# Per-engine turn tables for interleaving the batches, and the padded width of the shared augmented feature buffer of layer 1

A Trainium2 kernel in raw Bass, reviewed for correctness before it was run.

## The reference

~~~python
import numpy as np
import jax
import jax.numpy as jnp
def _softmax(x, axis=-1):
    return jax.nn.softmax(x, axis=axis)
def _gelu(x):
    return jax.nn.gelu(x, approximate=True)
def _silu(x):
    return jax.nn.silu(x)
def _sigmoid(x):
    return jax.nn.sigmoid(x)
def _layernorm(x, axis=-1, eps=1e-5):
    m = jnp.mean(x, axis=axis, keepdims=True)
    v = jnp.var(x, axis=axis, keepdims=True)
    return (x - m) / jnp.sqrt(v + eps)
def _scatter_add(tgt, idx, src, axis=0):
    return tgt.at[idx].add(src)
def _segment_sum(src, seg, n):
    return jax.ops.segment_sum(src, seg, n)
kernel_name = 'mk_adj_preln_d4_adj_256_7150a2'
def setup_inputs(seed: int = 0):
    np.random.seed(seed)
    _w = jnp.asarray
    def _rec_inputs():
        import jax
        import jax.numpy as jnp
        _gk = jax.random.key(seed)
        x = -0.0005207 + 1.001 * jax.random.normal(jax.random.fold_in(_gk, 1), (32, 512, 256), jnp.float32)
        _w = (1.0 + jnp.arange(512, dtype=jnp.float32)) ** -0.5
        _w = _w / _w.mean()
        _pij = jnp.clip(0.015625 * _w[:, None] * _w[None, :], 0.0, 1.0)
        _a = jax.random.uniform(jax.random.fold_in(_gk, 2), (512, 512)) < _pij
        adj = _a.astype(jnp.int32)
        return x, adj
    x, adj = _rec_inputs()
    def _L0_gnn_setup():
        import jax, jax.numpy as jnp
        import numpy as np
        B, N, IN_F = (8, 1024, 256)
        N_H, D_F = (4, 64)
        NEG_SLOPE = 0.2
        key = jax.random.key(seed)
        k1, k2, k3, k4 = jax.random.split(key, 4)
        h = jax.random.normal(k1, (B, N, IN_F), dtype=jnp.float32)
        adj = jax.random.randint(k2, (N, N), 0, 2, dtype=jnp.int32)
        W = jax.random.normal(k3, (IN_F, N_H * D_F), dtype=jnp.float32) * IN_F ** (-0.5)
        a = jax.random.normal(k4, (N_H, 2 * D_F), dtype=jnp.float32) * D_F ** (-0.5)
        return {'h': h, 'adj': adj, 'W': W, 'a': a}
    _L0_gnn_all = _L0_gnn_setup()
    _L0_gnn_in = {k: v for k, v in _L0_gnn_all.items() if k in ('W', 'a', )}
    del _L0_gnn_all
    def _L1_gnn_setup():
        import jax, jax.numpy as jnp
        import numpy as np
        ALPHA = 0.2
        NEG_INF = -9000000000000000.0
        def _gat(inp, adj_mask, W, a):
            h = jnp.matmul(inp, W)
            F_ = h.shape[-1]
            f1 = jnp.matmul(h, a[:F_, 0])
            f2 = jnp.matmul(h, a[F_:, 0])
            e = jax.nn.leaky_relu(f1[:, :, None] + f2[:, None, :], ALPHA)
            if adj_mask is not None:
                e = jnp.where(adj_mask[None, :, :] > 0, e, NEG_INF)
            att = jax.nn.softmax(e, axis=2)
            h_prime = jnp.einsum('bij,bjf->bif', att, h)
            return jax.nn.elu(h_prime)
        key = jax.random.key(seed)
        ks = jax.random.split(key, 10)
        B, N, Fin, H, O = (16, 1024, 256, 512, 256)
        def xavier(k, shape):
            fan_in, fan_out = (shape[0], shape[-1])
            bound = 1.414 * np.sqrt(6.0 / (fan_in + fan_out))
            return jax.random.uniform(k, shape, jnp.float32, -bound, bound)
        return {'x': jax.random.normal(ks[0], (B, N, Fin), jnp.float32), 'adj': jax.random.randint(ks[1], (N, N), 0, 2, jnp.int32), 'mlp1_w': xavier(ks[2], (Fin, H)), 'mlp1_b': jnp.zeros((H,), jnp.float32), 'mlp2_w': xavier(ks[3], (H, O)), 'mlp2_b': jnp.zeros((O,), jnp.float32), 'W_fc': xavier(ks[4], (H, H)), 'a_fc': xavier(ks[5], (2 * H, 1)), 'W_hand': xavier(ks[6], (O, O)), 'a_hand': xavier(ks[7], (2 * O, 1))}
    _L1_gnn_all = _L1_gnn_setup()
    _L1_gnn_in = {k: v for k, v in _L1_gnn_all.items() if k in ('mlp1_w', 'mlp1_b', 'mlp2_w', 'mlp2_b', 'W_fc', 'a_fc', 'W_hand', 'a_hand', )}
    del _L1_gnn_all
    def _L2_gnn_setup():
        import jax, jax.numpy as jnp
        import numpy as np
        LEAKY_ALPHA = 0.2
        key = jax.random.key(seed)
        k1, k2, k3, k4 = jax.random.split(key, 4)
        B, N, Fin, Fout = (8, 2048, 256, 256)
        h = jax.random.normal(k1, (B, N, Fin), dtype=jnp.float32)
        adj = jax.random.randint(k2, (N, N), 0, 2, dtype=jnp.int32)
        W = jax.random.normal(k3, (Fin, Fout), dtype=jnp.float32) * (1.414 * (6.0 / (Fin + Fout)) ** 0.5)
        a = jax.random.normal(k4, (2 * Fout, 1), dtype=jnp.float32) * (1.414 * (6.0 / (2 * Fout + 1)) ** 0.5)
        return {'h': h, 'adj': adj, 'W': W, 'a': a}
    _L2_gnn_all = _L2_gnn_setup()
    _L2_gnn_in = {k: v for k, v in _L2_gnn_all.items() if k in ('W', 'a', )}
    del _L2_gnn_all
    def _L3_gnn_setup():
        import jax, jax.numpy as jnp
        import numpy as np
        IN_F = 256
        OUT_F = 256
        ALPHA = 0.01
        NEG_INF = -1000000000.0
        key = jax.random.key(seed)
        k_inp, k_adj, k_W, k_a = jax.random.split(key, 4)
        inp = jax.random.normal(k_inp, (8, 2048, IN_F), dtype=jnp.float32)
        adj = jax.random.randint(k_adj, (2048, 2048), 0, 2, dtype=jnp.int32)
        gain = 1.414
        lim_W = gain * np.sqrt(6.0 / (IN_F + OUT_F))
        W = jax.random.uniform(k_W, (IN_F, OUT_F), minval=-lim_W, maxval=lim_W, dtype=jnp.float32)
        lim_a = gain * np.sqrt(6.0 / (2 * OUT_F + 1))
        a = jax.random.uniform(k_a, (2 * OUT_F, 1), minval=-lim_a, maxval=lim_a, dtype=jnp.float32)
        return {'inp': inp, 'adj': adj, 'W': W, 'a': a}
    _L3_gnn_all = _L3_gnn_setup()
    _L3_gnn_in = {k: v for k, v in _L3_gnn_all.items() if k in ('W', 'a', )}
    del _L3_gnn_all
    return {
        "x": x,
        "adj": adj,
        "L0_gnn_W": _L0_gnn_in["W"],
        "L0_gnn_a": _L0_gnn_in["a"],
        "L1_gnn_mlp1_w": _L1_gnn_in["mlp1_w"],
        "L1_gnn_mlp1_b": _L1_gnn_in["mlp1_b"],
        "L1_gnn_mlp2_w": _L1_gnn_in["mlp2_w"],
        "L1_gnn_mlp2_b": _L1_gnn_in["mlp2_b"],
        "L1_gnn_W_fc": _L1_gnn_in["W_fc"],
        "L1_gnn_a_fc": _L1_gnn_in["a_fc"],
        "L1_gnn_W_hand": _L1_gnn_in["W_hand"],
        "L1_gnn_a_hand": _L1_gnn_in["a_hand"],
        "L2_gnn_W": _L2_gnn_in["W"],
        "L2_gnn_a": _L2_gnn_in["a"],
        "L3_gnn_W": _L3_gnn_in["W"],
        "L3_gnn_a": _L3_gnn_in["a"],
    }
def reference(x, adj, L0_gnn_W, L0_gnn_a, L1_gnn_mlp1_w, L1_gnn_mlp1_b, L1_gnn_mlp2_w, L1_gnn_mlp2_b, L1_gnn_W_fc, L1_gnn_a_fc, L1_gnn_W_hand, L1_gnn_a_hand, L2_gnn_W, L2_gnn_a, L3_gnn_W, L3_gnn_a):
    import jax
    import jax.numpy as jnp
    def _L0_gnn_ref(h, adj, W, a):
        import jax, jax.numpy as jnp
        import numpy as np
        B, N, IN_F = (8, 1024, 256)
        N_H, D_F = (4, 64)
        NEG_SLOPE = 0.2
        Wh = (h @ W).reshape(h.shape[0], h.shape[1], N_H, D_F)
        a_src, a_dst = (a[:, :D_F], a[:, D_F:])
        s_src = jnp.einsum('bnhd,hd->bnh', Wh, a_src)
        s_dst = jnp.einsum('bnhd,hd->bnh', Wh, a_dst)
        e = s_src[:, :, None, :] + s_dst[:, None, :, :]
        e = jnp.where(e > 0, e, NEG_SLOPE * e)
        mask = (adj != 0)[None, :, :, None]
        e = jnp.where(mask, e, -jnp.inf)
        alpha = jax.nn.softmax(e, axis=2)
        alpha = jnp.nan_to_num(alpha, nan=0.0)
        h_out = jnp.einsum('bijh,bjhd->bihd', alpha, Wh)
        h_out = h_out.reshape(h.shape[0], h.shape[1], N_H * D_F)
        return jax.nn.elu(h_out)
    def _L1_gnn_ref(x, adj, mlp1_w, mlp1_b, mlp2_w, mlp2_b, W_fc, a_fc, W_hand, a_hand):
        import jax, jax.numpy as jnp
        import numpy as np
        ALPHA = 0.2
        NEG_INF = -9000000000000000.0
        def _gat(inp, adj_mask, W, a):
            h = jnp.matmul(inp, W)
            F_ = h.shape[-1]
            f1 = jnp.matmul(h, a[:F_, 0])
            f2 = jnp.matmul(h, a[F_:, 0])
            e = jax.nn.leaky_relu(f1[:, :, None] + f2[:, None, :], ALPHA)
            if adj_mask is not None:
                e = jnp.where(adj_mask[None, :, :] > 0, e, NEG_INF)
            att = jax.nn.softmax(e, axis=2)
            h_prime = jnp.einsum('bij,bjf->bif', att, h)
            return jax.nn.elu(h_prime)
        out = jax.nn.relu(jnp.matmul(x, mlp1_w) + mlp1_b)
        residual = out
        out = _gat(jax.nn.relu(out), None, W_fc, a_fc)
        out = jax.nn.elu(out) + residual
        out = jax.nn.relu(jnp.matmul(out, mlp2_w) + mlp2_b)
        residual = out
        out = _gat(jax.nn.relu(out), adj, W_hand, a_hand)
        out = jax.nn.elu(out) + residual
        return jax.nn.relu(out)
    def _L2_gnn_ref(h, adj, W, a):
        import jax, jax.numpy as jnp
        import numpy as np
        LEAKY_ALPHA = 0.2
        Fout = W.shape[1]
        Wh = jnp.einsum('bnf,fo->bno', h, W)
        a1 = a[:Fout, 0]
        a2 = a[Fout:, 0]
        s_i = Wh @ a1
        s_j = Wh @ a2
        e = jax.nn.leaky_relu(s_i[:, :, None] + s_j[:, None, :], negative_slope=LEAKY_ALPHA)
        N = Wh.shape[1]
        mask = (adj > 0) | jnp.eye(N, dtype=bool)
        e = jnp.where(mask[None, :, :], e, -jnp.inf)
        attention = jax.nn.softmax(e, axis=-1)
        attention = jnp.nan_to_num(attention, nan=0.0)
        h_prime = jnp.einsum('bij,bjo->bio', attention, Wh)
        return jax.nn.elu(h_prime)
    def _L3_gnn_ref(inp, adj, W, a):
        import jax, jax.numpy as jnp
        import numpy as np
        IN_F = 256
        OUT_F = 256
        ALPHA = 0.01
        NEG_INF = -1000000000.0
        h = jnp.matmul(inp, W)
        a1 = a[:OUT_F, 0]
        a2 = a[OUT_F:, 0]
        e_src = jnp.einsum('bnf,f->bn', h, a1)
        e_dst = jnp.einsum('bnf,f->bn', h, a2)
        e = jax.nn.leaky_relu(e_src[:, :, None] + e_dst[:, None, :], negative_slope=ALPHA)
        e = jnp.where(adj[None, :, :] == 0, NEG_INF, e)
        attention = jax.nn.softmax(e, axis=-1)
        h_prime = jnp.matmul(attention, h)
        return jax.nn.relu(h_prime)
    h = jnp.maximum(_layernorm(x, axis=-1), 0.0)
    x = x + _L0_gnn_ref(h, adj, L0_gnn_W, L0_gnn_a)
    h = jnp.maximum(_layernorm(x, axis=-1), 0.0)
    x = x + _L1_gnn_ref(h, adj, L1_gnn_mlp1_w, L1_gnn_mlp1_b, L1_gnn_mlp2_w, L1_gnn_mlp2_b, L1_gnn_W_fc, L1_gnn_a_fc, L1_gnn_W_hand, L1_gnn_a_hand)
    h = jnp.maximum(_layernorm(x, axis=-1), 0.0)
    x = x + _L2_gnn_ref(h, adj, L2_gnn_W, L2_gnn_a)
    h = jnp.maximum(_layernorm(x, axis=-1), 0.0)
    x = x + _L3_gnn_ref(h, adj, L3_gnn_W, L3_gnn_a)
    return x
_drawn_inputs = setup_inputs
def setup_inputs(seed=0):
    import zlib
    import numpy as np
    out = dict(_drawn_inputs(seed))
    spreads = {'L1_gnn_mlp1_b': (0.0, 0.1), 'L1_gnn_mlp2_b': (0.0, 0.1)}
    factors = {'L1_gnn_a_hand': 3.073}
    for name, (base, spread) in spreads.items():
        noise = np.random.default_rng([zlib.crc32(name.encode()), seed]).standard_normal(out[name].shape)
        drawn = base * np.exp(spread * noise) if base else spread * noise
        out[name] = jnp.asarray(drawn.astype(out[name].dtype))
    for name, factor in factors.items():
        out[name] = (out[name] * factor).astype(out[name].dtype)
    return out
~~~

## The kernel before

This version deadlocked:

~~~text
DeadlockException: Deadlock detected!
simulate(): machine quiescent with 5 timeline(s) still parked — deadlock:
  core 0 I-452: parked on SemWait { wait: SyncWait { sync_type: semaphore, id: 97, ant_name: Some("barrier_Pool_Activation_PE_DVE_SP_release"), wait_mode: sem_ge_imm, wait_value: Some(1), wait_reg: None }, receive_overhead_ns: 4 }
  core 0 I-454: parked on SemWait { wait: SyncWait { sync_type: semaphore, id: 97, ant_name: Some("barrier_Pool_Activation_PE_DVE_SP_release"), wait_mode: sem_ge_imm, wait_value: Some(1), wait_reg: None }, receive_overhead_ns: 12 }
  core 0 I-456: parked on SemWait { wait: SyncWait { sync_type: semaphore, id: 97, ant_name: Some("barrier_Pool_Activation_PE_DVE_SP_release"), wait_mode: sem_ge_imm, wait_value: Some(1), wait_reg: None }, receive_overhead_ns: 11 }
  core 0 I-460: parked on SemWait { wait: SyncWait { sync_type: semaphore, id: 96, ant_name: Some("barrier_Pool_Activation_PE_DVE_SP_gather"), wait_mode: sem_ge_imm, wait_value: Some(4), wait_reg: None }, receive_overhead_ns: 8 }
  core 0 I-85: parked on SemWait { wait: SyncWait { sync_type: semaphore, id: 209, ant_name: Some("xout0"), wait_mode: sem_ge_imm, wait_value: Some(128), wait_reg: None }, receive_overhead_ns: 0 }
  Core 0: SP is stuck at I-85 (EventSemaphore, just after kernel.py:207): xout0 (Sem209) is 0 and must be >= 128. Nothing found on this core adds to it.
[cut]
~~~

Parts that the change does not touch are left out, as marked.

~~~python
from contextlib import ExitStack
import concourse.bass as bass
from concourse import mybir
ALU = mybir.AluOpType
ACT = mybir.ActivationFunctionType
F32 = mybir.dt.float32
F32R = mybir.dt.float32r
I32 = mybir.dt.int32
U8 = mybir.dt.uint8
AXX = mybir.AxisListType.X
B, N, F = 32, 512, 256
NBLK = 4
PTILES = 5
TINY = 1e-37
EPS = 1e-5
SHIFT = 30.0
LANES = 3
RINGS = ((0, 1, 2), (3, 4, 5), (6, 7))
XSLOTS = 4
PARTS2 = ("hi", "lo")
SHARED = {
    "stat": (4, 4, 2), "ve": (4,), "rs": (4,), "hn": (4, 4), "hT": (4, 2), "hThi": (4, 2), "hTlo": (4, 2),
    "h": (5, 4), "raw": (5, 4), "sc": (5, 5), "TM": (5,), "E": (5, 3), "row": (8,),
    "P": (8, 4), "hw": (3, 4), "att": (3, 4), "den": (3, 4, 2), "hs": (2, 2), "S": (2,), "Sb": (2,),
}
ONCE = {
    "rowc": (1,), "hw0": (4,), "att0": (4, 4), "den0": (4, 2), "y0": (4,), "e0": (4, 2), "x0": (4, 2),
    "m1": (4,), "m1a": (4,), "o1hi": (4,), "o1lo": (4,), "hs2": (4,), "hA": (4,), "hAlo": (4,), "hB": (4,), "hBlo": (4,),
    "Phi": (4,), "Plo": (4,), "attf": (8,), "rDf": (4,),
    "ef": (8, 2), "mf": (8,), "ef2": (8,), "zf": (8,), "zT": (4,), "o2": (4,), "o2hi": (4,), "o2lo": (4,),
    "m2": (2,), "m2a": (2,), "o3hi": (2,), "o3lo": (2,), "r3": (2,), "r3c": (2,),
    "yh": (4,), "yh2": (4,), "eh": (4,), "mh": (4,), "eh2": (4,), "gh": (4,), "xh": (4, 2),
    "e2": (4, 2), "x2": (4, 2), "y3": (4,), "x3": (4, 2),
}
USES = (
    [("hT0", k, "hTlo", (0, k)) for k in range(2)] + [("h0", i, "raw", (0, i)) for i in range(4)]
    + [("TM0", 0, "sc", (0, 1)), ("row", 0, "P", (0, 3))]
    + [u for h in range(4) for u in (
        ([("row", h + 1, "P", (h + 1, 3))] if h < 3 else []) + [("att0", h, "y0", (h,))])]
    + [("hT1", k, "hTlo", (1, k)) for k in range(2)] + [("m1", i, "m1a", (i,)) for i in range(4)]
    + [("h1", i, "hAlo", (i,)) for i in range(4)]
    + [("TM1", 0, "sc", (1, 1)), ("hs2", 0, "hBlo", (0,)), ("row", 4, "rowc", (0,))]
    + [("hs2", i, "hBlo", (i,)) for i in range(1, 4)]
    + [("attf", q, "ef", (q, 1)) for q in range(8)] + [("zT", k, "o2", (k,)) for k in range(4)]
    + [("m2", 0, "m2a", (0,)), ("m2", 1, "m2a", (1,)), ("S", 0, "Sb", (0,))]
    + [("r3", i, "r3c", (i,)) for i in range(2)]
    + [("h2", i, "raw", (2, i)) for i in range(4)] + [("TM2", 0, "sc", (2, 1)), ("row", 5, "P", (5, 3))]
    + [("att0b", i, "yh", (i,)) for i in range(4)]
    + [("hT2", k, "hTlo", (2, k)) for k in range(2)] + [("h3", i, "raw", (3, i)) for i in range(4)]
    + [("TM3", 0, "sc", (3, 1)), ("row", 6, "P", (6, 3))] + [("att1b", i, "e2", (i, 1)) for i in range(4)]
    + [("hT3", k, "hTlo", (3, k)) for k in range(2)] + [("S", 1, "Sb", (1,))]
    + [("h4", i, "raw", (4, i)) for i in range(4)]
    + [("TM4", 0, "sc", (4, 1)), ("row", 7, "P", (7, 3))] + [("att2b", i, "y3", (i,)) for i in range(4)]
)
USE_AT = {(name, i): n for n, (name, i, _, _) in enumerate(USES)}
TURNS = {"pe": ("", "", ""), "dve": ("", "", ""), "act": ("", "", ""), "pool": ("", "", ""), "sp": ("", "", "")}
FIRST, ENDS = 3, 4
def in_turns(batch, turns, loading):
    going, loads = {}, loading()
    def go(b):
        if 0 <= b < B:
            if b not in going:
                going[b] = batch(b)
            next(going[b], None)
    start, cycle, end = turns
    for c in start:
        if c == "w":
            next(loads, None)
        else:
            go(int(c))
    for t in range(FIRST, B - ENDS):
        for c in cycle:
            go(t - int(c))
    for c in end:
        go(B - 1 - int(c))
    for left in [loads] + list(going.values()):
        for _ in left:
            pass
class Waits:
    def __init__(self, e):
        self.e, self.seen = e, {}
    def wait_ge(self, sem, value):
        if value > self.seen.get(sem.name, 0):
            self.seen[sem.name] = value
            self.e.wait_ge(sem, value)
def build(nc, x_d, adj_d, L0_W, L0_a, m1_w, m1_b, m2_w, m2_b, fc_w, fc_a, ha_w, ha_a, L2_W, L2_a, L3_W, L3_a, out_d):
    ctx = ExitStack()
    with ctx:
        def sb(name, shape, dt=F32):
            return ctx.enter_context(nc.sbuf_tensor(name, shape, dt))
        def new_sem(name):
            return ctx.enter_context(nc.semaphore(name))
        bank = [ctx.enter_context(nc.psum_tensor(f"bank{i}", [128, 512], F32)) for i in range(8)]
        identr = sb("identr", [128, 128], F32R)
        ident = identr[:, :].bitcast(F32)
        kshift = sb("kshift", [128, 1])
        kshift2 = sb("kshift2", [128, 1])
        minus1 = sb("minus1", [128, 1])
        mhalf = sb("mhalf", [128, NBLK])
        maskT = {k: sb(f"mask_{k}", [128, NBLK, N], U8) for k in ("ne", "gt", "self")}
        empty = {k: sb(f"empty_{k}", [128, NBLK]) for k in ("ne", "gt")}
        b1 = sb("b1", [128, 4])
        b2 = sb("b2", [128, 2])
        def weights(name, kb, fo, nq):
            return {"hi": sb(name + "_hi", [128, kb, fo + nq], F32R),
                    "lo": sb(name + "_lo", [128, kb, fo + nq], F32R), "kb": kb, "fo": fo, "nq": nq}
        W0 = weights("w0", 2, 256, 8)
        WM1 = weights("wm1", 2, 512, 0)
        WFC = weights("wfc", 4, 512, 2)
        WM2 = weights("wm2", 4, 256, 0)
        WHA = weights("wha", 2, 256, 2)
        W2 = weights("w2", 2, 256, 2)
        W3 = weights("w3", 2, 256, 2)
        xs = [sb(f"x{i}", [128, NBLK, F]) for i in range(XSLOTS)]
        R = [sb(f"R{s}", [128, PTILES, N]) for s in range(LANES)]
        Z = [sb(f"Z{s}", [128, 2080]) for s in range(LANES)]
        raw = [Z[s][:, 0:1056].rearrange("p (b n) -> p b n", n=264) for s in range(LANES)]
        hns = [Z[s][:, 0:1024].rearrange("p (b n) -> p b n", n=256) for s in range(LANES)]
        ends = [Z[s][:, 1056:2080] for s in range(LANES)]
        hT = [{p: sb(f"hT{s}{p}", [128, 2, N], F32R) for p in PARTS2} for s in range(LANES)]
        hws = [sb(f"hw{s}", [128, NBLK, 264]) for s in range(LANES)]
        hvs = [hws[s].rearrange("p b (h n) -> p b h n", n=66) for s in range(LANES)]
        rowt = [sb(f"rowt{s}", [128, N]) for s in range(LANES)]
        O1 = sb("O1", [128, 4, N])
        HA = {p: sb(f"HA{p}", [128, NBLK, F + 1], F32R) for p in PARTS2}
        HB = [{p: hT[s][p].rearrange("p k (h n) -> p (k h) n", n=F) for p in PARTS2} for s in range(LANES)]
        r3b = [[rowt[s][:, :].rearrange("p (i n) -> p i n", n=F), R[s][:, 4, :].rearrange("p (i n) -> p i n", n=F)]
               for s in range(LANES)]
        oT = {p: sb(f"oT{p}", [128, 4, N], F32R) for p in PARTS2}
        NH = 4
        sm = [{
            "st": sb(f"st{s}", [128, NBLK, 6]), "mv": sb(f"mv{s}", [128, NBLK, 2]),
            "ve": sb(f"ve{s}", [128, NBLK]), "rs": sb(f"rs{s}", [128, NBLK]),
            "tm": sb(f"tm{s}", [128, NH]),
            "T": sb(f"T{s}", [128, NH]), "A": sb(f"A{s}", [128, 3, NH, NBLK]),
            "E": sb(f"E{s}", [128, 3, NH, NBLK]),
            "D": sb(f"D{s}", [128, NH, NBLK]), "rD": sb(f"rD{s}", [128, NH, NBLK]),
            "hs": sb(f"hs{s}", [128, 2]), "hsr": sb(f"hsr{s}", [128, 2, 2], F32R),
            "Sb": sb(f"Sb{s}", [128, F]),
        } for s in range(LANES)]
        sems = {k: [new_sem(f"{k}_{s}") for s in range(LANES)] for k in SHARED}
        sems.update({k: [new_sem(k)] for k in ONCE})
        xin = [new_sem(f"xin{i}") for i in range(XSLOTS)]
        xout = [new_sem(f"xout{i}") for i in range(XSLOTS)]
        s_const, s_id, s_bias, s_az, s_mrow, s_mT, s_mEa, s_mEv, s_self, s_empty = (new_sem(n) for n in (
            "const", "ident", "bias", "az", "mrow", "mT", "mEa", "mEv", "self", "empty"))
        s_zero, s_whi, s_wlo0, s_wlo, s_wT, s_wTe, s_wA, s_wAl = (new_sem(n) for n in (
            "zero", "whi", "wlo0", "wlo", "wT", "wTe", "wA", "wAl"))
        s_wl = [new_sem(f"wl{n}") for n in range(7)]
        s_al = [new_sem(f"al{n}") for n in range(7)]
        s_adj = [new_sem(f"adj{n}") for n in range(2)]
        def up(kind, b):
            return sems[kind][b % LANES if kind in SHARED else 0]
        def at(kind, b, *i):
            shape = SHARED[kind] if kind in SHARED else ONCE[kind]
            n = b // LANES if kind in SHARED else b
            for k, size in zip(i, shape, strict=True):
                n = n * size + k
            return up(kind, b), n + 1
        def f32(ap):
            return ap.bitcast(F32)
        def bank_no(b, name, i=0):
            ring = RINGS[b % LANES]
            return ring[(b // LANES * len(USES) + USE_AT[name, i]) % len(ring)]
        def bank_of(b, name, i=0):
            return bank[bank_no(b, name, i)]
        def freed(b, name, i=0):
            ring = RINGS[b % LANES]
            n = b // LANES * len(USES) + USE_AT[name, i] - len(ring)
            if n < 0:
                return (s_wAl, 16) if b % LANES == 2 else (s_id, 1)
            _, _, kind, k = USES[n % len(USES)]
            return at(kind, n // len(USES) * LANES + b % LANES, *k)
        x_v = x_d.rearrange("n (p b) f -> n p b f", b=NBLK)
        o_v = out_d.rearrange("n (p b) f -> n p b f", b=NBLK)
        adj_v = adj_d.rearrange("(p b) j -> p b j", b=NBLK)
        x3 = xs[3].rearrange("p b f -> p (b f)")
        id_st, wT, a_flat = x3[:, 512:640], rowt[1], x3[:, 640:676]
        adj_st = R[0][:, 0:4, :].bitcast(I32)
        mrow = {"ne": R[1][:, 0:4, :], "gt": R[2][:, 0:4, :]}
        tiles0 = [R[1][:, 4, :], Z[2][:, 0:1024], O1.rearrange("p b n -> p (b n)"), Z[2][:, 1056:2080],
                  R[2][:, 4, :], rowt[2], x3[:, 0:512]]
        LOADS = [(W0, L0_W, "heads", a_flat[:, 0:16]), (WM1, m1_w, None, None), (WFC, fc_w, fc_a, a_flat[:, 16:24]),
                 (WM2, m2_w, None, None), (WHA, ha_w, ha_a, a_flat[:, 24:28]), (W2, L2_W, L2_a, a_flat[:, 28:32]),
                 (W3, L3_W, L3_a, a_flat[:, 32:36])]
        K_BEFORE = [sum(w["kb"] for w, _, _, _ in LOADS[:n]) for n in range(8)]
        staged = [t[:, 0:w["kb"] * w["fo"]].rearrange("p (k n) -> p k n", n=w["fo"])
                  for t, (w, _, _, _) in zip(tiles0, LOADS, strict=True)]
        a_st = [None if a is None else a.rearrange("p (k q) -> p k q", q=w["nq"]) for w, _, _, a in LOADS]
        GROUPS = [(0, (0, 1))] + [(2, (k,)) for k in range(4)] + [(n, (0, 1)) for n in (4, 5, 6)]
        def load_weights(e, n):
            wt, w_d, _, _ = LOADS[n]
            e.dma_start(staged[n], w_d.rearrange("(k p) n -> p k n", p=128)).then_inc(s_wl[n], 16)
        def load_scores(e, w, n):
# ... lines 195 to 309 left out
        def vector_group(e, w, g):
# ... lines 311 to 317 left out
            w.wait_ge(s_wAl, 2 * g + 1)
            e.tensor_tensor(wt["lo"][:, cols, fo:fo + nq], src, f32(wt["hi"][:, cols, fo:fo + nq]),
                            ALU.subtract).then_inc(s_wAl)
            yield
        def vector_rows(e, w, k):
            op = ALU.not_equal if k == "ne" else ALU.is_gt
            for half in range(2):
                cols = slice(2 * half, 2 * half + 2)
                w.wait_ge(s_adj[half], 16)
                e.tensor_scalar(mrow[k][:, cols, :], adj_st[:, cols, :], 0.0, None, op).then_inc(s_mrow)
                yield
        def vector_masks(e, w, k):
# ... lines 330 to 334 left out
        def vector_empty(e, w, n, k):
            w.wait_ge(s_mrow, 2 * n + 2)
            e.tensor_reduce(empty[k][:, :], mrow[k], AXX, ALU.max).then_inc(s_empty)
            w.wait_ge(s_empty, 2 * n + 1)
            e.tensor_scalar(empty[k][:, :], empty[k][:, :], -1.0, 1.0, ALU.mult, ALU.add).then_inc(s_empty)
            yield
        def vector_loads(e, w):
            yield from entry(e, w, 0)
            for k in range(2):
                w.wait_ge(s_whi, k + 1)
                e.tensor_tensor(W0["lo"][:, k, 0:256], staged[0][:, k, :], f32(W0["hi"][:, k, 0:256]),
                                ALU.subtract).then_inc(s_wlo0)
                yield
# ... lines 348 to 369 left out
        def gpsimd_lo(e, w, n):
            wt = LOADS[n][0]
            for k in range(wt["kb"]):
                w.wait_ge(s_whi, K_BEFORE[n] + k + 1)
                e.tensor_tensor(wt["lo"][:, k, 0:wt["fo"]], staged[n][:, k, :], f32(wt["hi"][:, k, 0:wt["fo"]]),
                                ALU.subtract).then_inc(s_wlo)
                yield
# ... lines 377 to 388 left out
        def tensor_batch(e, w, b):
# ... lines 390 to 401 left out
            def project(l, src, wt, f0, ready):
                n = 256 + wt["nq"]
                for i in range(NBLK):
# ... lines 405 to 407 left out
                    for k in range(wt["kb"]):
                        w.wait_ge(*ready[k])
                        ins = mm3(e, bk[:, 0:n], (src["hi"][:, k, cols], src["lo"][:, k, cols]),
                                  (wt["hi"][:, k, f0:f0 + n], wt["lo"][:, k, f0:f0 + n]), k == 0, k == wt["kb"] - 1)
                    ins.then_inc(up("h", b))
                    yield
# ... lines 414 to 430 left out
                yield
            def attend(a, l, p):
                for i in range(NBLK):
                    w.wait_ge(*freed(b, f"att{a}b", i))
                    bk = bank_of(b, f"att{a}b", i)
                    for j in range(NBLK):
                        w.wait_ge(*at("hw", b, l - 2, j))
                        w.wait_ge(*at("P", b, p, j))
                        ins = e.matmul(bk[:, 0:257], P[:, j, i * 128:(i + 1) * 128], hw[:, j, 0:257],
                                       start=(j == 0), stop=(j == NBLK - 1))
                        if j < NBLK - 1 and not i:
                            yield
                    ins.then_inc(up("att", b))
                    yield
            def sums(q, wt):
                w.wait_ge(*at("hs", b, q, 1))
                w.wait_ge(*freed(b, "S", q))
                bk = bank_of(b, "S", q)
                for k in range(2):
                    a = tuple(m["hsr"][:, k, p:p + 1].broadcast_to([128, 128]) for p in range(2))
                    i = mm3(e, bk[:, 0:256], a, (wt["hi"][:, k, 0:256], wt["lo"][:, k, 0:256]), k == 0, k == 1)
                i.then_inc(up("S", b))
                yield
            yield from turn(0)
            w.wait_ge(s_wAl, 2)
            w.wait_ge(s_wlo0, 2)
            yield from project(0, hT[s], W0, 0, [at("hTlo", b, 0, k) for k in range(2)])
            yield from top(0, 4)
            yield from row(0, 0, 0)
            for h in range(4):
                if h < 3:
                    yield from row(h + 1, 0, h + 1)
                w.wait_ge(*freed(b, "att0", h))
                bk = bank_of(b, "att0", h)
                for j in range(NBLK):
                    w.wait_ge(*at("hw0", b, j))
                    w.wait_ge(*at("P", b, h, j))
                    for i in range(NBLK):
                        ins = e.matmul(bk[:, i * 66:i * 66 + 65], P[:, (4 * h + j) % PTILES, i * 128:(i + 1) * 128],
                                       hv[:, j, h, 0:65], start=(j == 0 and i == 0), stop=(j == NBLK - 1),
                                       skip_group_check=True)
                    ins.then_inc(up("att0", b))
                    yield
            yield from turn(1)
            w.wait_ge(s_wlo, K_BEFORE[2] - 2)
            for fo in range(4):
                w.wait_ge(*freed(b, "m1", fo))
                cols = slice(fo * 128, (fo + 1) * 128)
                for k in range(2):
                    w.wait_ge(*at("hTlo", b, 1, k))
                    i = mm3(e, bank_of(b, "m1", fo)[:, :], (WM1["hi"][:, k, cols], WM1["lo"][:, k, cols]),
                            (hT[s]["hi"][:, k, :], hT[s]["lo"][:, k, :]), k == 0, k == 1)
                i.then_inc(up("m1", b))
                yield
            w.wait_ge(s_wAl, 10)
            w.wait_ge(s_wlo, K_BEFORE[3] - 2)
            yield from project(1, oT, WFC, 256, [at("o1lo", b, k) for k in range(4)])
            yield from top(1, 1)
            for n in range(NBLK):
                if n == 1:
                    yield from row(4, 1, 0)
                w.wait_ge(*freed(b, "hs2", n))
                cols = slice(n * 128, (n + 1) * 128)
                for k in range(4):
                    i = mm3(e, bank_of(b, "hs2", n)[:, 0:256], (oT["hi"][:, k, cols], oT["lo"][:, k, cols]),
                            (WFC["hi"][:, k, 0:256], WFC["lo"][:, k, 0:256]), k == 0, k == 3)
                i.then_inc(up("hs2", b))
                yield
            for q in range(8):
                i, H, n = q // 2, (HA, HB[s])[q % 2], 257 - q % 2
                cols = slice(i * 128, (i + 1) * 128)
                w.wait_ge(*freed(b, "attf", q))
                for j in range(NBLK):
                    w.wait_ge(*at("Plo", b, j))
                    w.wait_ge(*at(("hAlo", "hBlo")[q % 2], b, j))
                    ins = mm3(e, bank_of(b, "attf", q)[:, 0:n], (oT["hi"][:, j, cols], oT["lo"][:, j, cols]),
                              (H["hi"][:, j, 0:n], H["lo"][:, j, 0:n]), j == 0, j == NBLK - 1)
                    if j < NBLK - 1 and not i:
                        yield
                ins.then_inc(up("attf", b))
                yield
            for fo in range(4):
                w.wait_ge(*freed(b, "zT", fo))
                bk = bank_of(b, "zT", fo)
                c0 = (fo * 128 + 256) % 512
                for n in range(NBLK):
                    w.wait_ge(*at("zf", b, 7))
                    i = e.transpose(bk[:, n * 128:(n + 1) * 128], Z[s][:, n * 512 + c0:n * 512 + c0 + 128], ident[:, :])
                i.then_inc(up("zT", b))
                yield
            w.wait_ge(s_wlo, K_BEFORE[4] - 2)
            for k in range(4):
                for fo in range(2):
                    if k == 0:
                        w.wait_ge(*freed(b, "m2", fo))
                    cols = slice(fo * 128, (fo + 1) * 128)
                    w.wait_ge(*at("o2lo", b, k))
                    i = mm3(e, bank_of(b, "m2", fo)[:, :], (WM2["hi"][:, k, cols], WM2["lo"][:, k, cols]),
                            (oT["hi"][:, k, :], oT["lo"][:, k, :]), k == 0, k == 3)
                    if k == 3:
                        i.then_inc(up("m2", b))
                yield
            w.wait_ge(s_wlo, K_BEFORE[5] - 2)
            yield from sums(0, WHA)
            for bp in range(2):
                w.wait_ge(*at("m2a", b, 1))
                w.wait_ge(*freed(b, "r3", bp))
                bk = bank_of(b, "r3", bp)
                for bb in range(2):
                    for k in range(2):
                        c0 = k * 512 + (2 * bp + bb) * 128
                        i = e.transpose(bk[:, bb * 256 + k * 128:bb * 256 + (k + 1) * 128], ends[s][:, c0:c0 + 128],
                                        ident[:, :])
                i.then_inc(up("r3", b))
                yield
            w.wait_ge(s_wAl, 12)
            yield from project(2, hT[s], WHA, 0, [at("o3lo", b, k) for k in range(2)])
            yield from top(2, 1)
            yield from row(5, 2, 0)
            yield from attend(0, 2, 5)
            yield from turn(2)
            w.wait_ge(s_wAl, 14)
            w.wait_ge(s_wlo, K_BEFORE[6] - 2)
            yield from project(3, hT[s], W2, 0, [at("hTlo", b, 2, k) for k in range(2)])
            yield from top(3, 1)
            yield from row(6, 3, 0)
            yield from attend(1, 3, 6)
            yield from turn(3)
            w.wait_ge(s_wAl, 16)
            w.wait_ge(s_wlo, K_BEFORE[7] - 2)
            yield from sums(1, W3)
            yield from project(4, hT[s], W3, 0, [at("hTlo", b, 3, k) for k in range(2)])
            yield from top(4, 1)
            yield from row(7, 4, 0)
            yield from attend(2, 4, 7)
        def stats(e, w, b, l, n):
            m = sm[b % LANES]
            e.bn_stats(m["st"][:, n, :], xs[b % XSLOTS][:, n, :]).then_inc(up("stat", b))
            w.wait_ge(*at("stat", b, l, n, 0))
            e.bn_aggr(m["mv"][:, n, :], m["st"][:, n, :]).then_inc(up("stat", b))
        def variance(e, w, b, l):
            m = sm[b % LANES]
            w.wait_ge(*at("stat", b, l, 3, 1))
            e.tensor_scalar(m["ve"][:, :], m["mv"][:, :, 1], EPS, None, ALU.add).then_inc(up("ve", b))
        def entry(e, w, b):
            if b < B:
# ... lines 577 to 584 left out
        def vector_batch(e, w, b):
# ... lines 586 to 588 left out
            def normalize(l):
                w.wait_ge(*at("rs", b, l))
                for n in range(NBLK):
                    e.tensor_scalar(hn[:, n, :], x[:, n, :], m["mv"][:, n, 0:1], m["rs"][:, n:n + 1],
                                    ALU.subtract, ALU.mult).then_inc(up("hn", b))
                    yield
                for k in range(2):
                    w.wait_ge(*at("hThi", b, l, k))
                    e.scalar_tensor_tensor(hT[s]["lo"][:, k, :], bank_of(b, f"hT{l}", k)[:, :], 0.0,
                                           f32(hT[s]["hi"][:, k, :]), ALU.max, ALU.subtract).then_inc(up("hTlo", b))
                    yield
            def scores(l, nh):
# ... lines 601 to 611 left out
                w.wait_ge(*at("sc", b, l, 2))
                e.tensor_scalar(m["A"][:, 1, 0:nh, :], m["A"][:, 1, 0:nh, :], 0.0, None, ALU.max).then_inc(up("sc", b))
                yield
            def weigh(p, l, h, kind):
# ... lines 616 to 623 left out
                for j in range(NBLK):
# ... lines 625 to 627 left out
                    e.scalar_tensor_tensor(P[:, t, :], bank_of(b, "row", p)[:, :], m["E"][:, 1, h, j:j + 1],
                                           mask[:, j, :], ALU.max, ALU.mult).then_inc(up("P", b))
                    yield
            def divisor(a, i):
                bk = bank_of(b, f"att{a}b", i)
                w.wait_ge(*at("att", b, a, i))
                e.tensor_scalar(m["D"][:, 0, i:i + 1], bk[:, 256:257], TINY, None, ALU.max).then_inc(up("den", b))
                w.wait_ge(*at("den", b, a, i, 0))
                e.reciprocal(m["rD"][:, 0, i:i + 1], m["D"][:, 0, i:i + 1]).then_inc(up("den", b))
# ... lines 637 to 642 left out
            def low_part(kind, name):
                H = HA if kind == "hA" else HB[s]
                for n in range(NBLK):
                    w.wait_ge(*at(kind, b, n))
                    e.tensor_tensor(H["lo"][:, n, 0:F], bank_of(b, name, n)[:, 0:F], f32(H["hi"][:, n, 0:F]),
                                    ALU.subtract).then_inc(up(kind + "lo", b))
                    yield
            if b == 2:
# ... lines 651 to 658 left out
            for n in range(NBLK):
                wb = hv[:, n, :, 64:65].broadcast_to([128, 4, 64])
                e.tensor_tensor(hv[:, n, :, 0:64], rv[:, n], wb, ALU.mult).then_inc(up("hw0", b))
                yield
            if b == 0:
# ... lines 664 to 675 left out
            for h in range(4):
# ... lines 677 to 679 left out
                w.wait_ge(*at("att0", b, h, 3))
                e.tensor_scalar(m["D"][:, h, :], ov[:, :, 64], TINY, None, ALU.max).then_inc(up("den0", b))
                w.wait_ge(*at("den0", b, h, 0))
                e.reciprocal(m["rD"][:, h, :], m["D"][:, h, :]).then_inc(up("den0", b))
# ... lines 684 to 687 left out
                w.wait_ge(*at("den0", b, h, 1))
                e.tensor_tensor(y, ov[:, :, 0:64], rb, ALU.mult).then_inc(up("y0", b))
                yield
                w.wait_ge(*at("e0", b, h, 1))
# ... lines 692 to 708 left out
            for j in range(NBLK):
                e.tensor_scalar(P[:, j, :], rowt[s][:, 0:512], m["E"][:, 2, 0, j:j + 1], m["E"][:, 1, 0, j:j + 1],
                                ALU.mult, ALU.max).then_inc(up("P", b))
                yield
            def small(q):
                ex = exf(q)
                w.wait_ge(*at("ef", b, q, 1))
                e.tensor_scalar(ex, ex, 1.0, None, ALU.min).then_inc(up("mf", b))
                yield
            def joined(q):
# ... lines 719 to 734 left out
            for k in range(4):
# ... lines 736 to 738 left out
                if k:
                    w.wait_ge(*at("o2hi", b, k - 1))
                    e.tensor_tensor(oT["lo"][:, k - 1, :], O1[:, k - 1, :], f32(oT["hi"][:, k - 1, :]),
                                    ALU.subtract).then_inc(up("o2lo", b))
                    yield
            w.wait_ge(*at("o2hi", b, 3))
            e.tensor_tensor(oT["lo"][:, 3, :], O1[:, 3, :], f32(oT["hi"][:, 3, :]), ALU.subtract).then_inc(up("o2lo", b))
            yield
            for k in range(2):
                w.wait_ge(*at("o3hi", b, k))
                e.tensor_tensor(hT[s]["lo"][:, k, :], ends[s][:, k * 512:(k + 1) * 512], f32(hT[s]["hi"][:, k, :]),
                                ALU.subtract).then_inc(up("o3lo", b))
                yield
# ... lines 752 to 754 left out
            def first(i):
# ... lines 756 to 758 left out
                e.scalar_tensor_tensor(tA[:, i, :], m["Sb"][:, :], empty["gt"][:, i:i + 1], tA[:, i, :],
                                       ALU.mult, ALU.add).then_inc(up("yh2", b))
                yield
            def second(i):
                w.wait_ge(*at("eh", b, i))
                e.tensor_scalar(tB[:, i, :], tB[:, i, :], 1.0, None, ALU.min).then_inc(up("mh", b))
                w.wait_ge(*at("r3c", b, i // 2))
                e.scalar_tensor_tensor(tA[:, i, :], tA[:, i, :], 0.0, r3b[s][i // 2][:, i % 2, :],
# ... lines 767 to 812 left out
            def finish3(i):
# ... lines 814 to 816 left out
                e.scalar_tensor_tensor(tA[:, i, :], m["Sb"][:, :], empty["ne"][:, i:i + 1], tA[:, i, :],
                                       ALU.mult, ALU.add).then_inc(up("x3", b))
                w.wait_ge(*at("x3", b, i, 0))
                e.scalar_tensor_tensor(x[:, i, :], tA[:, i, :], 0.0, x[:, i, :], ALU.max, ALU.add).then_inc(up("x3", b))
# ... lines 821 to 826 left out
        def scalar_batch(e, w, b):
# ... lines 828 to 884 left out
            for n in range(NBLK):
                w.wait_ge(*at("h", b, 1, n))
                e.copy(raw[s][:, n, 256:258], bank_of(b, "h1", n)[:, 256:258]).then_inc(up("raw", b))
                e.copy(HA["hi"][:, n, 0:F], bank_of(b, "h1", n)[:, 0:F]).then_inc(up("hA", b))
                yield
            yield from exps(1, 1, 0.2, m["E"][:, 2, 0:1, :])
# ... lines 891 to 898 left out
            for n in range(NBLK):
                w.wait_ge(*at("hs2", b, n))
                e.copy(HB[s]["hi"][:, n, :], bank_of(b, "hs2", n)[:, 0:F]).then_inc(up("hB", b))
                yield
            for j in range(NBLK):
# ... lines 904 to 966 left out
                w.wait_ge(*at("den", b, 1, i, 1))
                bk = bank_of(b, "att1b", i)
                e.activation(tA[:, i, :], bk[:, 0:256], ACT.Relu, scale=m["rD"][:, 0, i:i + 1]).then_inc(up("e2", b))
                e.activation(tB[:, i, :], bk[:, 0:256], ACT.Exp, scale=m["rD"][:, 0, i:i + 1]).then_inc(up("e2", b))
                yield
            yield from relu_hi(3)
            w.wait_ge(*at("S", b, 1))
            e.activation(m["Sb"][:, :], bank_of(b, "S", 1)[:, 0:256], ACT.Copy, scale=1.0 / N).then_inc(up("Sb", b))
            yield
            yield from evacuate(4, 258)
            yield from exps(4, 1, 0.01, wcol)
            yield from scale(4)
            for i in range(NBLK):
                w.wait_ge(*at("den", b, 2, i, 1))
                e.activation(tA[:, i, :], bank_of(b, "att2b", i)[:, 0:256], ACT.Copy,
                             scale=m["rD"][:, 0, i:i + 1]).then_inc(up("y3", b))
                yield
        def power(e, w, b, l):
            if b < B:
                m = sm[b % LANES]
                w.wait_ge(*at("ve", b, l))
                e.tensor_tensor(m["rs"][:, :], m["ve"][:, :], mhalf[:, :], ALU.pow).then_inc(up("rs", b))
            yield
        def pool_batch(e, w, b):
            yield from power(e, w, b, 1)
            for fo in range(4):
                w.wait_ge(*at("o1hi", b, fo))
                e.tensor_tensor(oT["lo"][:, fo, :], O1[:, fo, :], f32(oT["hi"][:, fo, :]),
                                ALU.subtract).then_inc(up("o1lo", b))
                yield
            for j in range(NBLK):
                w.wait_ge(*at("Phi", b, j))
                e.tensor_tensor(oT["lo"][:, j, :], R[b % LANES][:, j, :], f32(oT["hi"][:, j, :]),
                                ALU.subtract).then_inc(up("Plo", b))
                yield
            yield from power(e, w, b, 2)
            yield from power(e, w, b, 3)
            yield from power(e, w, b + LANES, 0)
        block = ctx.enter_context(nc.Block())
        def sync_batch(e, w, b):
            n = b + LANES
            if n < B:
                if n >= XSLOTS:
                    w.wait_ge(xout[n % XSLOTS], 16 * (n // XSLOTS))
                else:
                    w.wait_ge(s_id, 1)
                    w.wait_ge(s_wlo, K_BEFORE[7] - 2)
                    w.wait_ge(s_wA, 8)
                e.dma_start(xs[n % XSLOTS][:, :, :], x_v[n]).then_inc(xin[n % XSLOTS], 16)
            yield
            w.wait_ge(*at("x3", b, 3, 1))
            e.dma_start(o_v[b], xs[b % XSLOTS][:, :, :]).then_inc(xout[b % XSLOTS], 16)
            yield
        @block.sync
        def _(e):
            w = Waits(e)
            sync_loads(e, w)
            in_turns(lambda b: sync_batch(e, w, b), TURNS["sp"], lambda: iter(()))
            for i in range(XSLOTS):
                w.wait_ge(xout[i], 16 * (B // XSLOTS))
        @block.tensor
        def _(e):
            w = Waits(e)
            in_turns(lambda b: tensor_batch(e, w, b), TURNS["pe"], lambda: tensor_loads(e, w))
        @block.vector
        def _(e):
            w = Waits(e)
            e.memset(a_st[0], 0.0).then_inc(s_az)
            w.wait_ge(s_const, 1)
            e.tensor_scalar(HA["hi"][:, :, F], mhalf[:, :], -2.0, None, ALU.mult)
            e.tensor_scalar(HA["lo"][:, :, F], mhalf[:, :], 0.0, None, ALU.mult)
            e.tensor_copy(identr[:, :], id_st).then_inc(s_id)
            in_turns(lambda b: vector_batch(e, w, b), TURNS["dve"], lambda: vector_loads(e, w))
        @block.scalar
        def _(e):
            w = Waits(e)
            in_turns(lambda b: scalar_batch(e, w, b), TURNS["act"], lambda: scalar_loads(e, w))
        @block.gpsimd
        def _(e):
            w = Waits(e)
            e.memset(kshift[:, :], SHIFT)
            e.memset(kshift2[:, :], 2.0 * SHIFT)
            e.memset(minus1[:, :], -1.0)
            e.memset(mhalf[:, :], -0.5)
            e.memset(id_st, 0.0).then_inc(s_zero)
            w.wait_ge(s_zero, 1)
            e.affine_select(out=id_st, in_=id_st, compare_op=ALU.not_equal, fill=1.0, base=0, pattern=[[-1, 128]],
                            channel_multiplier=1).then_inc(s_const)
            in_turns(lambda b: pool_batch(e, w, b), TURNS["pool"], lambda: gpsimd_loads(e, w))
_INS = ["x", "adj", "L0_gnn_W", "L0_gnn_a", "L1_gnn_mlp1_w", "L1_gnn_mlp1_b", "L1_gnn_mlp2_w", "L1_gnn_mlp2_b",
        "L1_gnn_W_fc", "L1_gnn_a_fc", "L1_gnn_W_hand", "L1_gnn_a_hand", "L2_gnn_W", "L2_gnn_a", "L3_gnn_W",
        "L3_gnn_a"]
def kernel(**inputs):
    import numpy as _np
    import concourse.bacc as _bacc
    from concourse import mybir as _mybir
    from concourse.bass_utils import run_bass_kernel_spmd as _run
    nc = _bacc.Bacc("TRN2", target_bir_lowering=False, num_devices=1)
    arrays, args = {}, []
    for name in _INS:
        a = _np.ascontiguousarray(inputs[name])
        arrays[f"in_{name}_dram"] = a
        args.append(nc.dram_tensor(f"in_{name}_dram", a.shape, _mybir.dt.from_np(a.dtype), kind="ExternalInput").ap())
    args.append(nc.dram_tensor("out_0_dram", (B, N, F), F32, kind="ExternalOutput").ap())
    build(nc, *args)
    r = _run(nc, [arrays], core_ids=[0])
    return r.results[0]["out_0_dram"]
~~~

## The change

Each engine's program is a set of per-batch generators, and `TURNS` now fixes the order in which each engine steps through them: a ramp-up mixed with the weight loads, a steady cycle over batches t, t-1 and t-2 (on Pool and SP only t-1 and t-2), and a drain. Three batches in separate lanes then overlap on PE, DVE and ACT. The shared buffer `HA`, whose column 256 of ones yields the softmax denominator, gains a zero column, so the split-precision `attf` matmul streams 258 columns instead of 257.

~~~diff
--- before.py
+++ after.py
@@ -52,9 +52,63 @@
     + [("h4", i, "raw", (4, i)) for i in range(4)]
     + [("TM4", 0, "sc", (4, 1)), ("row", 7, "P", (7, 3))] + [("att2b", i, "y3", (i,)) for i in range(4)]
 )
 USE_AT = {(name, i): n for n, (name, i, _, _) in enumerate(USES)}
-TURNS = {"pe": ("", "", ""), "dve": ("", "", ""), "act": ("", "", ""), "pool": ("", "", ""), "sp": ("", "", "")}
+TURNS = {
+    "pe": (
+        ("wwww00ww0000ww0w0w0w0w0w000w0w0w00w0w00000000ww1w00w1000011w00001100010001w1110101000000000000111100"
+         "1010000011110000000101101220000000112211211211100120001010121011200000010112111112211211120102222010"
+         "11010210111222201111101121221200000001111"),
+        ("2200112111100001101221002212211200121102222212121111111011101210200021122121211112000001121111100100"
+         "122222221111"),
+        ("5354453444433334434554355443545454354535355535544343444444444535443535545434434544433335444454443343"
+         "5455544554454433422333322233234432444343432234332244424422433433233232333334423322442443323343333222"
+         "4233433333234344443343343332211222211112212332332223132312323133333112213222122222122332211132323122"
+         "3322223111122321222212112333322332232211200111100001110221002211220121021122222022110011111110112211"
+         "1022020101122111110200011111211021001022122112111100200000001101111001001001111111000000000000110011"
+         "1001100000011000000011011010000000110000000000000000000000000000000"),
+    ),
+    "dve": (
+        ("wwwwwwwww00w00www00wwwwww0w01w100000w0010000w00w00000w0w1000000ww00ww00000w0w0000w100100000w01010111"
+         "100010101011w10w100011000000010000w00000000000010111120002111111220010010011111012001111200110000000"
+         "0000010000120011121202022120001101211010120202001010210110221011121010111122110011012212011112110010"
+         "2022101120220010102112110200220000220"),
+        ("2100020111122221122220202222202122221012200110000102001212212211111200222210212112121011112211221110"
+         "10211022110110111122101222212110000200212210011102002022210222"),
+        ("4533335544544555445555355355553455355345543443433334554345553543354445455533554544453445454554434345"
+         "4445453444543543444444334355435544533553545434434534353353554333543554222243344444444224444444442333"
+         "4433234222422322423243443333222344244423432443342444333343223324333434334343342333333433424222233344"
+         "4424332333244324222344244432212231133122333311333333332133323133222211112133123332312322131232311331"
+         "2323223212233232312221122332222312211223222233232133322211333131122112212321313113312331213121220000"
+         "2112202202222222120222011221100010000200210222112111120221222221022101212120111112021112210110121110"
+         "0111111112022202111000202121201011020100002121010101120100111211111110211111120000011021011010001001"
+         "1111101001000101001100001011100100001000010001100100111100100001100000000000000000000000001000000000"
+         "0000110000000001000000000010000000"),
+    ),
+    "act": (
+        ("wwww00wwwww0ww000ww0ww0www0w0w0wwwww1ww0010w00000100111w0000100w000000000001000000000000000100000001"
+         "0000021020010102010200101010211120010200011101100100101011010111111111120110111001011100211111010101"
+         "12100211011000"),
+        ("2221102220122121202102001112201222211121211222112112211211111111011121121212121120211211211112101220"
+         "12111222"),
+        ("5535544553555445453453343345544545544545455455544544535444444444545444445454454535444454445345454445"
+         "3454455453434244243434434324422233344344424334343434343334342344333333333443233334343443334334333234"
+         "3343433423434343433223133123322331321311222332312322332332233323322323222222122223322222223323132232"
+         "2323223232322122123232323221212002211221210200201112021222121122121221211212121110111121211111211122"
+         "1112012111112112211202111101211211110011100101010221100101110001101110001001011000000000011000001011"
+         "000101001000101000110001000000100000000000000000001000000000100000000000"),
+    ),
+    "pool": (
+        ("wwwwwwwww00000wwwww0000w11ww1w1101w11100"),
+        ("111112111122"),
+        ("444445444455333334333342422223222233111112111120000010000102100"),
+    ),
+    "sp": (
+        ("001"),
+        ("21"),
+        ("12544331020"),
+    ),
+}
 FIRST, ENDS = 3, 4
 def in_turns(batch, turns, loading):
     going, loads = {}, loading()
     def go(b):
@@ -121,9 +175,9 @@
         hws = [sb(f"hw{s}", [128, NBLK, 264]) for s in range(LANES)]
         hvs = [hws[s].rearrange("p b (h n) -> p b h n", n=66) for s in range(LANES)]
         rowt = [sb(f"rowt{s}", [128, N]) for s in range(LANES)]
         O1 = sb("O1", [128, 4, N])
-        HA = {p: sb(f"HA{p}", [128, NBLK, F + 1], F32R) for p in PARTS2}
+        HA = {p: sb(f"HA{p}", [128, NBLK, F + 2], F32R) for p in PARTS2}
         HB = [{p: hT[s][p].rearrange("p k (h n) -> p (k h) n", n=F) for p in PARTS2} for s in range(LANES)]
         r3b = [[rowt[s][:, :].rearrange("p (i n) -> p i n", n=F), R[s][:, 4, :].rearrange("p (i n) -> p i n", n=F)]
                for s in range(LANES)]
         oT = {p: sb(f"oT{p}", [128, 4, N], F32R) for p in PARTS2}
@@ -496,9 +550,9 @@
                             (WFC["hi"][:, k, 0:256], WFC["lo"][:, k, 0:256]), k == 0, k == 3)
                 i.then_inc(up("hs2", b))
                 yield
             for q in range(8):
-                i, H, n = q // 2, (HA, HB[s])[q % 2], 257 - q % 2
+                i, H, n = q // 2, (HA, HB[s])[q % 2], 258 - q % 2 * 2
                 cols = slice(i * 128, (i + 1) * 128)
                 w.wait_ge(*freed(b, "attf", q))
                 for j in range(NBLK):
                     w.wait_ge(*at("Plo", b, j))
@@ -1032,10 +1086,10 @@
         def _(e):
             w = Waits(e)
             e.memset(a_st[0], 0.0).then_inc(s_az)
             w.wait_ge(s_const, 1)
-            e.tensor_scalar(HA["hi"][:, :, F], mhalf[:, :], -2.0, None, ALU.mult)
-            e.tensor_scalar(HA["lo"][:, :, F], mhalf[:, :], 0.0, None, ALU.mult)
+            for p, q, v in (("hi", F, -2.0), ("hi", F + 1, 0.0), ("lo", F, 0.0), ("lo", F + 1, 0.0)):
+                e.tensor_scalar(HA[p][:, :, q], mhalf[:, :], v, None, ALU.mult)
             e.tensor_copy(identr[:, :], id_st).then_inc(s_id)
             in_turns(lambda b: vector_batch(e, w, b), TURNS["dve"], lambda: vector_loads(e, w))
         @block.scalar
         def _(e):
~~~

## The check

The check is the build for the chip, then a run in the instruction-level simulator with its race detector on. The run must end, and the outputs must be finite and agree with the reference within bounds. The ways it can end:

A. it passes
B. a data race: two accesses to the same memory (SBUF, PSUM or DRAM) that nothing orders, a PSUM bank conflict among them
C. a semaphore race: a wait that different increments can meet, or an increment or clear that is not ordered with a wait and can change what the wait sees
D. deadlock or hang: instructions wait on each other for ever, whether the build finds the cycle, the simulator stops, or the run times out
E. NaN or inf turns up in an output or on the way
F. wrong values: finite, but they differ from the reference by more than the check allows
G. a read of memory that was never written or still holds another tile's data, or an access out of bounds
H. the build refuses the kernel: no space, an operand or instruction that the hardware rules do not allow, or a check of the builder such as low-precision accumulation
I. the chip stops the program with an error

## The review, before the run

**Why the earlier version hung.** With empty strings, `in_turns` never called `go`, so `going` stayed empty and only the loads ran. SP then waited on `xout0 >= 128` with no store issued. The loads did run to completion there, so the remaining risk lies in the batch bodies and in the tables.

**Table totals.**
- PE: `tensor_batch` gives 112 yields, taking `turn` as two and `top` and `row` as one each. The cycle has 112 entries: 27 zeros, 51 ones, 34 twos.
- PE ramp: it must hold 112 + 78 + 27 = 217 batch steps. It has 241 characters, 24 of them `w`, which fits.
- PE drain: it must hold 34 + 85 + 4·112 = 567, and it does.
- Pool: 12 yields. The cycle has nine ones and three twos, the ramp twelve zeros and nine ones. The drain has three 5s and twelve of each other digit.
- DVE: the cycle is 162 (40/58/64), the ramp 337 with 37 `w`, the drain 834 = 64 + 122 + 648. These agree with each other.
- ACT: the cycle is 108. It was not checked against the hidden body.

**SP and x slots.** Iteration t stores t-2, then loads t+2 into the same slot after `xout[n % XSLOTS]` reaches `16 * (n // XSLOTS)`. In the drain, loads 30 and 31 need 112, that is seven stores to slots 2 and 3. Stores 26 and 27 come first. Store 30 is issued before store 29. `x3` is one monotone counter, so 248 covers 240. Each slot ends at 8·16 = 128.

**Overtaking on single-copy semaphores.** A later batch passing an earlier one on a `ONCE` kind would hang or satisfy the wrong wait. The drain is the place for it.
- On PE, batch 28 reaches step 27 before batch 29 starts. The same holds for 29 and 30, and for 30 and 31.
- Batch 30 finishes `m2` (step 65) when batch 31 is near step 20, before it needs `oT`.
- Batch 29 ends when batch 30 is at step 81, and batch 30 ends when batch 31 is at step 81.
- On DVE, batch 30 has 39 steps left after batch 29's last, and batch 31 has seven left after batch 30's last.

**PSUM.** The order of `USES` matches PE's order, including `row` 4 between `hs2` 0 and 1, and `S` 0 before `r3`. The cycle never reaches t-3, so each lane's ring is walked in order. Each visible freeing kind follows the last reader: `hAlo` waits for `hA`, `hTlo` waits for `hThi`. `att0` starts only at j=0, i=0; the Trainium skill's PSUM page says that clears the bank's written bits, so the other three blocks overwrite first and then accumulate.

**HA.** DVE initialises all four extra columns: 1 and 0 in `hi`, zeros in `lo`. It does so after `s_const`, which covers `mhalf`. ACT and `low_part` write only `0:F`. PE waits on `hAlo`, a later DVE increment, so the constants precede the read. Reuse across batches is ordered through PE: `project(1)` of b+1 needs `o1lo`, after `oT` is released by batch b, and the ACT copy waits on that `h`. An output of 258 columns fits the 512-column bank, and column 256 keeps its meaning. The odd q use 256 columns, the width of `HB`.

**Space.** The buffers sum to about 209.7 kB per partition against roughly 213 kB usable (the Trainium skill's SBUF page). `HA` grows by 16 bytes per part.

**Weights.** The thresholds `s_wlo` 2, 6, 10, 12, 14, 16 and `s_wAl` 2, 10, 12, 14, 16 match `K_BEFORE` and `GROUPS`. Lane 2's banks wait for `s_wAl` 16.

**Numerics.** High and low parts recover most of fp32. Empty rows are handled by `TINY`, `empty` and `Sb`. The odd widths left (257 in `attend`, 65 in `att0`) appear to be plain fp32 matmuls.

**Least trusted.** The waits guarding `O1` and `oT` across batches on ACT and DVE are in omitted lines, as are those on staging areas (`R`, `Z[2]`, `O1`) when batches 0 to 2 first reuse them. The batch bodies run here for the first time in this form, so a missing wait would surface as a data race.

Chances: A 0.64, B 0.11, C 0.02, D 0.08, E 0.03, F 0.06, G 0.02, H 0.03, I 0.01.

Forecast: A

## The result

The version passed the check. It also gave the right result on a Trainium2 chip.

## Why

**The stores are now issued.** In the earlier version all five tables held empty strings, so `go` was never called and `going` stayed empty. SP ran its loads and then waited in its closing loop for `xout0` to reach 128. The only code that raises `xout` is the store in `sync_batch`, which was never built, and the tool reported that nothing on this core adds to it. With the tables filled, each of the four slots gets eight stores, and 8·16 = 128.

**SP does not wait on itself.** The load of batch n waits on `w.wait_ge(xout[n % XSLOTS], 16 * (n // XSLOTS))`, and SP itself issues the stores that raise this semaphore. In the drain `"12544331020"`, the `5` stores batch 26. The first `4` then loads batch 30, waiting for 112, which is seven stores to slot 2. The second `4` stores 27, and the first `3` loads 31 behind it. Had a `4` stood before the `5`, SP would have waited for its own later store and hung (not run).

**Lanes are not shared by two live batches on an engine.** Batches b and b+3 share a lane, its SBUF tiles and its bank ring. The cycles use only the digits 0, 1 and 2, which are three different lanes. The drains reach six batches, 26 to 31. On PE, DVE, ACT and Pool the last `5` precedes the first `2`, the last `4` the first `1`, and the last `3` the first `0`. Where the digits cover all of a batch's steps, each of these four engines therefore finishes the turns of a lane's old batch before it starts those of the new one. Across engines, `freed` and the counts from `at` do the ordering. An early digit would put lane work out of the order that `USES` assumes (not run).

**Totals matter through order.** A digit for a batch that has already ended is harmless, because `next(going[b], None)` does nothing on a finished generator. A missing step of a batch that some digit has named is made up by the closing loop over `[loads] + list(going.values())`, but only after every digit of the table. For a batch whose lane is used again, that puts the step behind the lane's next batch, which can hang (not run). Once every batch has been named by some digit, what a table can get wrong is the order of operations against the waits.

**Counters shared by all batches.** `x3` exists once and counts eight per batch. SP stores batch 30 before batch 29, waiting for 248 and then skipping 240. All the visible `x3` increments come from DVE, so this is sound if DVE reaches no `x3` step of batch 31 before those of batches 29 and 30. Its drain ends batch 29, then batch 30, with seven steps of batch 31 left; where the four `finish3` steps are called is in omitted lines.

**The wider `HA`.** The loop over `("hi", F, -2.0), ("hi", F + 1, 0.0), ("lo", F, 0.0), ("lo", F + 1, 0.0)` fills every column that the 258-wide matmul reads beyond `0:F`. Those writes raise no semaphore of their own. PE's wait on `hAlo` covers them, since that increment comes from a later DVE instruction. ACT and `low_part` write only `0:F`, so the constants survive every batch. Column 256 of `hi` is -0.5·-2.0 = 1, which keeps the row sum in its place. Leaving out a pair would have let the matmul read bytes never written (not run).

**PSUM in `att0`.** Only `start=(j == 0 and i == 0)` clears the bank. The other three blocks first overwrite and then accumulate in columns of their own. A start on every block at j = 0 would also clear the bits of blocks already written, and their later terms would overwrite (not run).

**What stays open.** No run shows the new tables with a 257-column `HA`. The earlier version never built the batch matmuls, so its run does not tell whether that width would have been refused or computed wrongly. The guards in the omitted lines are known only by the passing result, and no part was run alone.

## On a chip

A simulator pass leaves open real engine timing, such as whether the `HA` constants, which rely on later DVE increments, have landed when PE reads them; here the chip run gave the right result too, which closes this only for the run made. This rests on the code and on the Trainium skill's page "VectorE: DVE Perf Modes", which says that the drain between Vector instructions is not a data-visibility fence.

## The review in hindsight

The forecast was right. The steps that decided it were the account of the earlier hang, "`in_turns` never called `go`", and the walk through SP's drain with real values: loads 30 and 31 need 112, and stores 26 and 27 come first. The treatment of `HA` also held, from the four initialised columns to `hAlo` as the guard and `0:F` as the only range rewritten.

Two small weaknesses remain. The table totals were rightly checked for fit, but without saying why a fit is needed: a missing step would be issued by the closing loop, behind the lane's next batch, while a digit for a finished batch does nothing. And ACT was set aside as "not checked against the hidden body", although its ramp and drain could have been totalled against its cycle as was done for DVE, and its digit order read off the printed table. The simpler test that covers every compute engine, whether the last digit of a lane's old batch comes before the first digit of its next one, was not stated for the drains.

## What to carry to other kernels

When static tables drive the order of work on several engines, check both totals and order: on each engine that works in the lanes (PE, DVE, ACT and Pool here), the turns should cover every step of a batch whose lane is used again, and the turns of a batch that reuses a lane should start after those of the lane's previous batch have ended. Where one engine both issues a store and waits for it, walk the ramp and the drain with real semaphore values. When an operand is widened, find the write that fills every new column, the wait that covers that write, and any later writer that could spoil it. A run that hung before the main body was built says nothing about that body.
